# A change to a kernel

A Trainium2 kernel in raw Bass. Each change is traced through the code before it is run; then its result is given, and at the end why.

## The inputs

From the reference program:

~~~python
kernel_name = 'mk_gps_d2_gnn_r16_1d46fa'
~~~

The reference program's inputs, by name, type and shape:

~~~text
x: float32 [3125, 256]
src: int32 [100000]
dst: int32 [100000]
L0_gnn_W_ae: float32 [256, 512]
L0_gnn_b_ae: float32 [512]
L0_gnn_W1: float32 [512, 512]
L0_gnn_b1: float32 [512]
L0_gnn_W2: float32 [512, 256]
L0_gnn_b2: float32 [256]
L0_mix_Wq: float32 [256, 256]
L0_mix_Wkv: float32 [512, 256]
L0_mix_Wproj: float32 [256, 256]
L0_mix_bproj: float32 [256]
L0_ffn_W_gat: float32 [256, 16]
L0_ffn_att_src: float32 [4, 4]
L0_ffn_att_dst: float32 [4, 4]
L0_ffn_b_gat: float32 [16]
L0_ffn_ln_gamma: float32 [16]
L0_ffn_ln_beta: float32 [16]
L0_ffn_W1: float32 [4, 256, 512]
L0_ffn_b1: float32 [4, 512]
L0_ffn_W2: float32 [4, 512, 256]
L0_ffn_b2: float32 [4, 256]
L0_ffn_edge_index: int32 [2, 65536]
L1_gnn_W1: float32 [256, 256]
L1_gnn_W2: float32 [256, 256]
L1_mix_Wqkv: float32 [768, 256]
L1_mix_bqkv: float32 [768]
L1_mix_Wproj: float32 [256, 256]
L1_mix_bproj: float32 [256]
L1_mix_temperature: float32 [1, 8, 1, 1]
L1_ffn_Wr: float32 [256, 8]
L1_ffn_br: float32 [8]
L1_ffn_W1: float32 [8, 256, 256]
L1_ffn_b1: float32 [8, 256]
L1_ffn_g1: float32 [8, 256]
L1_ffn_be1: float32 [8, 256]
L1_ffn_m1: float32 [8, 256]
L1_ffn_v1: float32 [8, 256]
L1_ffn_W2: float32 [8, 256, 256]
L1_ffn_b2: float32 [8, 256]
L1_ffn_g2: float32 [8, 256]
L1_ffn_be2: float32 [8, 256]
L1_ffn_m2: float32 [8, 256]
L1_ffn_v2: float32 [8, 256]
L1_ffn_Wo: float32 [8, 256, 256]
L1_ffn_bo: float32 [8, 256]
~~~

## The kernel

This version passes the check below. Parts that the changes do not touch are left out, as marked.

~~~python
from contextlib import ExitStack, contextmanager
import concourse.bass as bass
from concourse import mybir
ALU = mybir.AluOpType
ACT = mybir.ActivationFunctionType
F32 = mybir.dt.float32
F32R = mybir.dt.float32r
BF16 = mybir.dt.bfloat16
FP16 = mybir.dt.float16
I32 = mybir.dt.int32
I16 = mybir.dt.int16
AX = mybir.AxisListType
RMAX = bass.bass_isa.ReduceOp.max
ds = bass.ds
# ... lines 15 to 17 left out
P = N // T
G = 5
TG = T // G
# ... lines 21 to 27 left out
GW = T * 25
# ... lines 29 to 33 left out
EXACT = 256.0
# ... lines 35 to 38 left out
SLOTS = 128
LISTROWS = ELIST // SLOTS + 125 + 1
LIST2 = LISTROWS * SLOTS
OWNERS = 125
DROPPED = 4095
PIECE = 16
# ... lines 45 to 53 left out
ACCS = 20
# ... lines 55 to 64 left out
X = DH + 1
def graph_kernel(nc, a, out):
    with ExitStack() as top:
# ... lines 68 to 79 left out
        ps = top.enter_context(nc.psum_tensor("ps", [128, 8, 512], F32))
        psflat = ps[:].rearrange("p b n -> p (b n)")
        adjacency = dram("adjacency", (T, 128, N))
        ranges_dram = dram("ranges_dram", (OWNERS, 2))
# ... lines 84 to 97 left out
        many_edges = keep("many_edges", [1, 1], I32)
# ... lines 99 to 166 left out
        code = sorting.enter_context(nc.sbuf_tensor("edge_code", [128, EW], F32))
        with ExitStack() as phase:
            def s(name, shape, dt=F32):
                return phase.enter_context(nc.sbuf_tensor(name, shape, dt))
            neg_group = s("neg_group", [128, OWNERS])
            col_iota = s("col_iota", [128, GW], I16)
            own_ident = s("own_ident", [128, TG, P + 1], BF16)
            loop_blocks = s("loop_blocks", [128, T - 1 + TG * GW], BF16)
            src_low = s("src_low", [128, CHUNKS_PAD])
            edge_key = s("edge_key", [128, CHUNKS_PAD])
            ranges_row = s("ranges_row", [1, OWNERS, 4], I32)
            with ExitStack() as prep, nc.Block() as block:
                def q(name, shape, dt=F32):
                    return prep.enter_context(nc.sbuf_tensor(name, shape, dt))
# ... lines 181 to 196 left out
                ranges_f = q("ranges_f", [1, OWNERS, 2])
                runs_sum = q("runs_sum", [1, OWNERS])
                runs_row = q("runs_row", [1, OWNERS])
# ... lines 200 to 230 left out
                def _(sp):
# ... lines 232 to 246 left out
                    sp.dma_start(ranges_dram, rng[0:OWNERS, :]).then_inc(range_out, 16)
# ... lines 248 to 257 left out
                def _(pool):
# ... lines 259 to 264 left out
                    iota(neg_group[:], [[-4096, OWNERS]], 0, 0)
                    iota(col_iota[:], [[1, GW]], 0, 0)
# ... lines 267 to 274 left out
                    nc.gpsimd.affine_select(out=tri[:], in_=tri[:], compare_op=ALU.is_gt, fill=0.0, base=0,
# ... lines 276 to 279 left out
                    nc.gpsimd.affine_select(out=loop_code[:], in_=loop_code[:], compare_op=ALU.is_gt, fill=0.0, base=N,
# ... lines 281 to 285 left out
                def _(pe):
                    for kind, edge_rows in enumerate((own_in_rows, local_in_rows, val_in_rows)):
                        pe.wait_ge(owned, kind + 1)
                        for i, (b, n) in enumerate(ROW_BLOCKS):
                            last = nc.tensor.transpose(psflat[:, kind * 1024 + b:kind * 1024 + b + n],
# ... lines 291 to 293 left out
                def _(act):
                    act.wait_ge(owned, 1)
                    nc.scalar.activation(row_parts[0][:], own_in_rows[:], ACT.Copy).then_inc(parts_out, 1)
                    for kind, edge_rows in enumerate((high_in_rows, low_in_rows)):
                        act.wait_ge(halved, kind + 1)
                        nc.scalar.activation(row_parts[1 + kind][:], edge_rows[:], ACT.Copy).then_inc(parts_out, 1)
                    for kind, to in enumerate((own_of, local_of)):
                        act.wait_ge(turned, kind + 1)
                        nc.scalar.activation(to[:], psflat[:, kind * 1024:kind * 1024 + EW], ACT.Copy)
                @block.vector
                def _(dve):
                    step = Steps(dve, dve_step)
                    def quotient(out, in_, d):
                        step(nc.vector.tensor_scalar(out, in_, -(d - 1) / 2, 1.0 / d, ALU.add, ALU.mult))
                        step(nc.vector.tensor_scalar(out, out, ROUND, ROUND, ALU.add, ALU.subtract))
                    dve.wait_ge(landed, 96)
                    dve.wait_ge(made, 12)
                    step(nc.vector.memset(own_ident[:], 0.0))
                    for k in range(TG):
                        own_cols = slice(k * OWN, (k + 1) * OWN)
                        step(nc.vector.tensor_copy(own_ident[:, k, own_cols], ident[:, own_cols]))
                    step(nc.vector.tensor_scalar(srcf[:], src_i[:], float(N - 1), None, ALU.min))
                    step(nc.vector.tensor_copy(dstf[:], dst_i[:]))
                    quotient(src_hi[:], srcf[:], P)
                    quotient(dst_hi[:], dstf[:], OWN)
                    step(nc.vector.tensor_scalar(neg_hi[:], dst_hi[:], -1.0, None, ALU.mult))
                    dve.sem_inc(keyed, 1)
                    step(nc.vector.scalar_tensor_tensor(src_low[:], src_hi[:], float(-P), srcf[:], ALU.mult, ALU.add))
                    step(nc.vector.scalar_tensor_tensor(edge_key[:], dstf[:], float(T), src_hi[:], ALU.mult, ALU.add))
                    step(nc.vector.scalar_tensor_tensor(edge_key[:], dst_hi[:], float(4096 - OWN * T), edge_key[:],
                                                        ALU.mult, ALU.add))
                    dve.wait_ge(reduced, 2)
                    step(nc.vector.tensor_scalar(touched[:], chunk_nmin[:], neg_col[:], None, ALU.is_ge))
                    step(nc.vector.scalar_tensor_tensor(touched[:], chunk_max[:], tile_col[:], touched[:],
                                                        ALU.is_ge, ALU.mult))
                    step(nc.vector.scalar_tensor_tensor(work[:], touched[:], -4096.0, chunk_iota[:],
                                                        ALU.mult, ALU.add))
                    step(nc.vector.tensor_reduce(rng[:, 0:1], work[:], AX.X, ALU.min))
                    step(nc.vector.tensor_scalar(rng[:, 0:1], rng[:, 0:1], 4096.0, float(CHUNKS), ALU.add, ALU.min))
                    step(nc.vector.scalar_tensor_tensor(work[:], chunk_iota[:], 1.0, touched[:], ALU.add, ALU.mult))
                    step(nc.vector.tensor_reduce(last[:], work[:], AX.X, ALU.max))
                    step(nc.vector.tensor_tensor(last[:], last[:], rng[:, 0:1], ALU.subtract))
                    step(nc.vector.tensor_scalar(last[:], last[:], 1.0 / RUN, (RUN - 1) / (2.0 * RUN), ALU.mult, ALU.add))
                    step(nc.vector.tensor_scalar(last[:], last[:], ROUND, ROUND, ALU.add, ALU.subtract))
                    step(nc.vector.tensor_scalar(rng[:, 1:2], last[:], 1.0, None, ALU.max))
                    dve.sem_inc(ranged, 1)
                    step(nc.vector.tensor_scalar(esrc[:], esrc_i[:], float(N - 1), None, ALU.min))
                    step(nc.vector.tensor_scalar(edst[:], edst_i[:], float(DROPPED), None, ALU.min))
                    quotient(own_in_rows[:], edst[:], OWN)
                    dve.sem_inc(owned, 1)
                    step(nc.vector.scalar_tensor_tensor(local_in_rows[:], own_in_rows[:], float(-OWN), edst[:],
                                                        ALU.mult, ALU.add))
                    dve.sem_inc(owned, 1)
                    step(nc.vector.tensor_scalar(val_in_rows[:], esrc[:], HERE, None, ALU.add))
                    dve.sem_inc(owned, 1)
                    quotient(high_in_rows[:], edst[:], DST_SPLIT)
                    dve.sem_inc(halved, 1)
                    step(nc.vector.scalar_tensor_tensor(low_in_rows[:], high_in_rows[:], float(-DST_SPLIT), edst[:],
                                                        ALU.mult, ALU.add))
                    dve.sem_inc(halved, 1)
                    dve.wait_ge(turned, 3)
                    dve.wait_ge(loops_marked, 1)
                    step(nc.vector.tensor_copy(code[:], psflat[:, 2048:2048 + EW]))
                    step(nc.vector.tensor_tensor(code[:, 0:LOOP_CHUNKS], code[:, 0:LOOP_CHUNKS], loop_code[:], ALU.add))
                    step(nc.vector.tensor_copy(code_i[:], code[:]))
                    step(nc.vector.tensor_copy(code[:], code_i[:].bitcast(FP16)))
                    step(nc.vector.tensor_scalar(pair_iota[:], part_iota[:], DST_SPLIT - 0.5, float(-DST_SPLIT), ALU.is_ge, ALU.mult))
                    step(nc.vector.tensor_tensor(pair_iota[:], pair_iota[:], part_iota[:], ALU.add))
                    dve.wait_ge(range_in, 16)
                    step(nc.vector.tensor_copy(ranges_row[:, :, 0], ranges_f[:, :, 0]))
                    step(nc.vector.tensor_copy(ranges_row[:, :, 1], ranges_f[:, :, 1]))
                    step(nc.vector.tensor_copy(runs_row[:], ranges_f[:, :, 1]))
                    step(nc.vector.tensor_tensor_scan(runs_sum[:], runs_row[:], runs_row[:], 0.0, ALU.add, ALU.max))
                    step(nc.vector.tensor_tensor(ranges_row[:, :, 2], runs_sum[:], runs_row[:], ALU.subtract))
                    step(nc.vector.tensor_copy(ranges_row[:, :, 3], runs_sum[:]))
            with ExitStack() as build, nc.Block() as block:
                def q(name, shape, dt=F32):
                    return build.enter_context(nc.sbuf_tensor(name, shape, dt))
                hot_src = q("hot_src", [128, RUN, P + 1], BF16)
                hot_key = q("hot_key", [128, RUN, GW], BF16)
                group_key = q("group_key", [128, TG, CHUNKS_PAD])
                counts = q("counts", [128, TG, GW])
                degree_part = q("degree_part", [T, N])
# ... lines 377 to 385 stand in the diff
                most_reduced = sem("deg_most_reduced")
                prepared = sem("counts_zeroed")
                hot_ready = sem("hot_ready")
                keys_made = sem("group_keys_made")
                keys_used = sem("group_keys_used")
                squared = sem("src_squared")
                act_hot_ready = sem("act_hot_ready")
                hot_used = sem("hot_used")
                group_out = sem("group_out")
                stored = [sem(f"adj_stored{k}") for k in range(TG)]
                parts_in = sem("degree_parts")
# ... lines 397 to 404 stand in the diff
                        ranges_row[0:1, ds(group, 1), :].rearrange("a g n -> a (g n)"), engines=[engine])
                    return (nc.s_assert_within(values[0], 0, CHUNKS, skip_runtime_bounds_check_because=why),
                            nc.s_assert_within(values[1], 1, CHUNKS // RUN + 1, skip_runtime_bounds_check_because=why),
                            values[2] & 0xFFFF,
                            values[3] & 0xFFFF)
                @block.gpsimd
                def _(pool):
                    with pool.Fori(0, T) as tile:
                        for k in range(TG):
                            group = tile * TG + k
                            first, runs, _, _ = ranges_of(mybir.EngineType.Pool, group)
                            alone(pool, keys_used, group + 1)
                            with pool.Fori(0, runs) as i:
                                chunk = nc.s_assert_within(
                                    first + i * RUN, 0, CHUNKS_PAD - RUN, skip_runtime_bounds_check_because=(
                                        "a group's runs end with its last chunk, or a run after the first"))
                                nc.gpsimd.tensor_tensor(group_key[:, k, ds(chunk, RUN)], edge_key[:, ds(chunk, RUN)],
                                                        neg_group[:, ds(group, 1)].to_broadcast([128, RUN]), ALU.add).then_inc(keys_made, 1)
                    pool.wait_ge(most_ready, 2)
                    nc.gpsimd.partition_all_reduce(deg_all[:], deg_most[:], 128, RMAX).then_inc(most_reduced, 1)
                @block.vector
                def _(dve):
# ... lines 427 to 434 stand in the diff
                            first, runs, before, _ = ranges_of(mybir.EngineType.DVE, group)
                            with dve.Fori(0, runs) as i:
                                for j in range(RUN):
                                    chunk = nc.s_assert_within(
                                        first + i * RUN + j, 0, CHUNKS_PAD - 1, skip_runtime_bounds_check_because=(
                                            "a group's runs end with its last chunk, or a run after the first"))
                                    n = before + i
                                    dve.wait_ge(hot_used, n * RUN + (j + 1))
                                    if j < RUN - 1:
                                        nc.vector.tensor_scalar(hot_src[:, j, 0:P], col_iota[:, 0:P],
                                                                src_low[:, ds(chunk, 1)], None, ALU.is_equal)
                                    if j == 0:
                                        dve.wait_ge(keys_made, n + 1)
                                    nc.vector.tensor_scalar(hot_key[:, j, :], col_iota[:], group_key[:, k, ds(chunk, 1)],
                                                            None, ALU.is_equal).then_inc(hot_ready, 1)
                            alone(dve, hot_ready, before * RUN + 1)
                            dve.sem_inc(keys_used, 1)
                    dve.wait_ge(parts_in, 16)
                    nc.vector.tensor_reduce(degree_row[:], degree_part[:].rearrange("t (d s) -> t d s", s=T), AX.X,
                                            ALU.add).then_inc(parts_summed, 1)
                    dve.wait_ge(sqrt_ready, 1)
# ... lines 456 to 464 stand in the diff
                    with pe.Fori(0, T) as tile:
                        for k in range(TG):
                            group = tile * TG + k
                            _, runs, before, _ = ranges_of(mybir.EngineType.PE, group)
                            sums = psflat[0:P + 1, SUM_BANK[k] * 512:SUM_BANK[k] * 512 + GW]
                            pe.wait_ge(group_out, group + (TG + 1 - SUM_BACK[k]))
                            for b, e in ((0, 512), (512, GW)):
                                nc.tensor.matmul(sums[:, b:e], own_ident[0:P, k, :],
                                                 loop_blocks[0:P, ds(tile * -1 + (T - 1 + k * GW + b), e - b)],
                                                 start=True, stop=True, skip_group_check=True)
                            with pe.Fori(0, runs) as i:
                                for j in range(RUN):
                                    pe.wait_ge(hot_ready, (before + i) * RUN + (j + 1))
                                    if j == RUN - 1:
                                        pe.wait_ge(act_hot_ready, before + i + 2)
                                    for b, e in ((0, 512), (512, GW)):
                                        last = nc.tensor.matmul(sums[:, b:e], hot_src[:, j, :], hot_key[:, j, b:e],
                                                                start=False, stop=True, skip_group_check=True)
                                    last.then_inc(hot_used, 1)
                    pe.wait_ge(parts_summed, 1)
                    nc.tensor.transpose(ps[0:P, 7, 0:T], degree_row[:], ident[0:T, 0:T]).then_inc(deg_ready, 1)
# ... lines 486 to 492 stand in the diff
                    def make_sources(group):
                        first, runs, before, upto = ranges_of(mybir.EngineType.Activation, group)
                        with act.Fori(0, runs) as i:
                            act.wait_ge(act_hot_ready, before + i + 1)
                            chunk = nc.s_assert_within(
                                first + i * RUN + (RUN - 1), 0, CHUNKS_PAD - 1, skip_runtime_bounds_check_because=(
                                    "a group's runs end with its last chunk, or a run after the first"))
                            nc.scalar.activation(apart_sq[:], col_iota[:, 0:P], ACT.Square,
                                                 bias=src_low[:, ds(chunk, 1)], scale=-1.0).then_inc(squared, 1)
                            act.wait_ge(squared, before + i + 1)
                            act.wait_ge(hot_used, (before + i) * RUN + RUN)
                            nc.scalar.activation(hot_src[:, RUN - 1, 0:P], apart_sq[:], ACT.Relu,
                                                 bias=ones[:, 0:1], scale=-1.0).then_inc(act_hot_ready, 1)
                        return upto
                    def take_out(tile, k, upto):
# ... lines 508 to 519 stand in the diff
                        for k in range(TG):
                            make_sources(tile * TG + k + 1)
                            _, _, _, upto = ranges_of(mybir.EngineType.Activation, tile * TG + k)
                            take_out(tile, k, upto)
                    for k in range(TG):
                        if k < TG - 1:
                            make_sources((T - 1) * TG + k + 1)
                        _, _, _, upto = ranges_of(mybir.EngineType.Activation, (T - 1) * TG + k)
                        take_out(T - 1, k, upto)
                    act.wait_ge(deg_ready, 1)
                    nc.scalar.activation(deg_sqrt[:], ps[0:P, 7, 0:T], ACT.Sqrt, bias=ones[0:P, 0:1]).then_inc(sqrt_ready, 1)
                @block.sync
                def _(sp):
                    with sp.Fori(0, T) as tile:
                        for k in range(TG):
                            alone(sp, group_out, tile * TG + (k + TG + 1))
                            sp.dma_start(adjacency[ds(tile, 1), :, k * GW:(k + 1) * GW].rearrange("a p n -> (a p) n"),
                                         counts[:, k, :]).then_inc(stored[k], 16)
                    for k in range(TG):
                        sp.wait_ge(stored[k], T * 16 + 16)
                    sp.dma_start(degree_part[:], adjacency[:, P, :]).then_inc(parts_in, 16)
                    sp.wait_ge(parts_in, 16)
        class FoldedWeights:
            def __init__(self, w, b, stack, flat):
                self.w, self.b = w, b
                self.w_ae = flat[:, 0:2 * HID].rearrange("p (c n) -> p c n", c=2)
                self.w_aeT = flat[:, 2 * HID:4 * HID].rearrange("p (k n) -> p k n", k=4)
                self.w1 = flat[:, 4 * HID:8 * HID].rearrange("p (k n) -> p k n", k=4)
                self.b_ae = stack.enter_context(nc.sbuf_tensor("b_ae", [128, 4], F32))
                self.landed = sem("fold_landed")
                self.turned = sem("fold_turned")
                self.turned_out = sem("fold_turned_out")
                self.folded = sem("folded")
                self.folded_out = sem("folded_out")
            def load(self, sp):
                with nc.allow_non_contiguous_dma(reason="biases as columns"):
                    for dst, src in ((self.w_ae, weight(a["L0_gnn_W_ae"])), (self.b_ae, column_chunks("L0_gnn_b_ae")),
                                     (self.w1, weight(a["L0_gnn_W1"]))):
                        sp.dma_start(dst[:], src).then_inc(self.landed, 16)
            def tensor(self, pe):
                pe.wait_ge(self.landed, 48)
                for c in range(2):
                    for k in range(4):
                        last = nc.tensor.transpose(ps[:, 5 + c, k * 128:(k + 1) * 128],
                                                   self.w_ae[:, c, k * 128:(k + 1) * 128], ident[:])
                    last.then_inc(self.turned, 1)
                pe.wait_ge(self.turned_out, 2)
                for c in range(2):
                    for k in range(4):
                        last = nc.tensor.matmul(ps[:, 5 + c, :], self.w_aeT[:, k, c * 128:(c + 1) * 128], self.w1[:, k, :],
                                                start=(k == 0), stop=(k == 3))
                    last.then_inc(self.folded, 1)
                for k in range(4):
                    last = nc.tensor.matmul(ps[0:1, 7, :], self.b_ae[:, k:k + 1], self.w1[:, k, :], start=(k == 0),
                                            stop=(k == 3))
                last.then_inc(self.folded, 1)
            def evict(self, act):
                for c in range(2):
                    act.wait_ge(self.turned, c + 1)
                    nc.scalar.activation(self.w_aeT[:, :, c * 128:(c + 1) * 128],
                                         ps[:, 5 + c, :].rearrange("p (k n) -> p k n", k=4),
                                         ACT.Copy).then_inc(self.turned_out, 1)
                for c in range(2):
                    act.wait_ge(self.folded, c + 1)
                    nc.scalar.activation(self.w[:, c, :], ps[:, 5 + c, :], ACT.Copy).then_inc(self.folded_out, 1)
                act.wait_ge(self.folded, 3)
                nc.scalar.activation(self.b[:], ps[0:1, 7, :], ACT.Copy).then_inc(self.folded_out, 1)
        with sorting, nc.Block() as block:
            def q(name, shape, dt=F32):
                return sorting.enter_context(nc.sbuf_tensor(name, shape, dt))
            own_in = [q(f"own_in{i}", [128, PIECE * 128], BF16) for i in range(2)]
            pair_in = [q(f"pair_in{i}", [128, PIECE * 128], BF16) for i in range(2)]
# ... lines 592 to 795 left out
            def _(act):
                folded.evict(act)
                with act.Fori(0, PIECES // 2) as two:
                    for i in range(2):
                        piece = two * 2 + i
                        alone(act, counted, piece + 3)
                        nc.scalar.activation(chunk_counts[:, 0:OWN, ds(piece * PIECE, PIECE)],
                                             ps[:, 4 + i, 0:PIECE * OWN].rearrange("p (c d) -> p d c", d=OWN),
                                             ACT.Copy).then_inc(counts_out, 1)
                for f in range(OWN // FIVE):
                    act.wait_ge(scanned, f + 1)
                    nc.scalar.activation(upto_hi[:, f * FIVE:(f + 1) * FIVE, :].rearrange("p d c -> p (d c)"),
                                         upto[f % 2][:], ACT.Copy).then_inc(hi_out, 1)
                def take_same(piece, i, four):
                    alone(act, matched, piece * 4 + (four + 9))
                    nc.scalar.activation(same[i][:, four * 4:four * 4 + 4, :].rearrange("p c e -> p (c e)"),
                                         ps[:, four, :], ACT.Relu, bias=minus1[:]).then_inc(same_out, 1)
                def make_slots(piece, i, four):
                    act.wait_ge(act_slots, piece * (PIECE // 2) + (PIECE + four * 2))
                    for k in range(2):
                        c = four * 4 + 2 * k + 1
                        nc.scalar.activation(slot_sq[:, k, :], row_iota[:, 0:SLOTS], ACT.Square, bias=slot_of[i][:, c:c + 1],
                                             scale=-1.0).then_inc(slots_squared, 1)
                    for k in range(2):
# ... lines 820 to 822 left out
                        nc.scalar.activation(slot_hot[:, c % RING, :], slot_sq[:, k, :], ACT.Relu,
                                             bias=code[:, ds(piece * PIECE + c, 1)],
# ... lines 825 to 849 left out
                nc.scalar.activation(list_codes, psflat[:, 6 * 512:6 * 512 + LISTROWS], ACT.Copy).then_inc(codes_out, 1)
                act.wait_ge(list_back, 1)
                whole = LISTROWS // 128
                nc.scalar.activation(list_turned[:, 0:whole, :].rearrange("p r s -> p (r s)"), psflat[:, 0:whole * 128],
                                     ACT.Copy).then_inc(list_back_out, 1)
                nc.scalar.activation(list_turned[0:LISTROWS % 128, whole, :], psflat[0:LISTROWS % 128, whole * 128:whole * 128 + 128],
                                     ACT.Copy).then_inc(list_back_out, 1)
            @block.vector
            def _(dve):
# ... lines 859 to 880 left out
                step(nc.vector.tensor_scalar(drop[:], own_of[:], OWNERS - 0.5, float(2 * LISTROWS), ALU.is_ge, ALU.mult))
# ... lines 882 to 892 left out
                for f in range(OWN // FIVE):
# ... lines 894 to 897 left out
                    step(nc.vector.tensor_copy(ends2[0:OWNERS, f * FIVE:(f + 1) * FIVE],
                                               upto[f % 2][0:OWNERS, :].rearrange("p (d c) -> p d c", c=EW)[:, :, EW - 1]))
# ... lines 900 to 905 left out
                step(nc.vector.tensor_copy(blocks2[0:OWNERS, :], blocks[0:OWNERS, :]))
# ... lines 907 to 909 left out
                step(nc.vector.tensor_copy(start2[0:OWNERS, :], ps[0:OWNERS, 3, 0:1]))
# ... lines 911 to 925 left out
                def pick(piece, i):
# ... lines 927 to 932 left out
                    step(nc.vector.tensor_reduce(pos[i][:], picked[:], AX.X, ALU.add))
# ... lines 934 to 997 left out
        def layer_norm(tag, xnT, parts=None, spill=False, pool_program=None, load=None):
            with ExitStack() as phase, nc.Block() as block:
# ... lines 1000 to 1081 left out
                def _(act):
# ... lines 1083 to 1085 left out
                    for t in range(T + 1 if parts else 0):
                        if t < T:
                            act.wait_ge(xs_ready, t + 1)
                            nc.scalar.activation(third(0, t), xs[:, t % TG, :], ACT.Copy,
                                                 scale=dinv[:, t:t + 1]).then_inc(first_out, 1)
                            nc.scalar.activation(scaled(t), xs[:, t % TG, :], ACT.Copy,
                                                 scale=dinv[:, t:t + 1]).then_inc(whole_out, 1)
                        if t >= 1:
                            b = t - 1
                            act.wait_ge(left_out, b + 1)
                            nc.scalar.activation(third(1, b), parts.left[:, b % TG, :],
                                                 ACT.Copy).then_inc(second_out, 1)
                            act.wait_ge(transposed, b + (TG + 1))
                            nc.scalar.activation(xnT[:, :, b * P:(b + 1) * P],
                                                 ps[:, b % TG, 0:2 * P].rearrange("p (c n) -> p c n", c=2),
                                                 ACT.Copy).then_inc(copied, 1)
                    if not parts:
                        with act.Fori(0, G) as g:
                            for j in range(TG):
                                t = g * TG + j
                                alone(act, transposed, t + (TG + 1))
                                nc.scalar.activation(xnT[:, :, ds(t * P, P)],
                                                     ps[:, j, 0:2 * P].rearrange("p (c n) -> p c n", c=2),
                                                     ACT.Copy).then_inc(copied, 1)
# ... lines 1110 to 1129 left out
        def aggregate_feed(tag, phase, parts, ahead, given=()):
# ... lines 1131 to 1156 left out
            def begin(pe):
                pe.sem_inc(summed, TG)
                pe.wait_ge(padded, count)
                return pe.value_load(many_edges[0:1, 0:1], min_val=0, max_val=1)
# ... lines 1161 to 1181 left out
        def aggregate_and_transpose(tag, parts, aggT, sT, ahead):
            width = C + 1
            with ExitStack() as phase, nc.Block() as block:
# ... lines 1185 to 1203 left out
                def _(act):
                    act.sem_inc(taken, TG)
                    with act.Fori(0, G) as g:
                        for j in range(TG):
                            t = g * TG + j
                            alone(act, summed, t + (TG + 1))
                            nc.scalar.activation(rowsb[:, j, 0:width], ps[0:P, j, 0:width], ACT.Copy,
# ... lines 1211 to 1262 left out
        with ExitStack() as layer:
# ... lines 1264 to 1266 left out
            with ExitStack() as conv:
# ... lines 1268 to 1276 left out
                with ExitStack() as phase, nc.Block() as block:
# ... lines 1278 to 1318 left out
                    def _(act):
                        act.wait_ge(landed, 32)
                        act.sem_inc(piece_out, 2)
                        with act.Fori(0, G) as g:
                            piece = 0
                            for first, n in HALVES:
                                for m in range(4):
                                    act.wait_ge(piece_done, g * 8 + (piece + 1))
                                    nc.scalar.activation(h1T[:, m, first:first + n], ps[:, piece % 2, 0:n], ACT.Sigmoid,
                                                         bias=b1[:, m:m + 1]).then_inc(piece_out, 1)
# ... lines 1329 to 1378 left out
            with ExitStack() as mix:
# ... lines 1380 to 1383 left out
                with ExitStack() as phase, nc.Block() as block:
# ... lines 1385 to 1406 left out
                    prepared = sem("mix0_prepared")
# ... lines 1408 to 1453 left out
                    def _(act):
                        with act.Fori(0, G) as g:
                            piece = 0
                            for first, n in HALVES:
                                for m in range(2):
                                    act.wait_ge(q_done, g * 4 + (piece + 1))
                                    nc.scalar.activation(neg[:, piece, 0:n], ps[:, piece % 2, 0:n], ACT.Relu,
# ... lines 1461 to 1465 left out
                            for j in range(TG):
                                act.wait_ge(kv_done, g * TG + (j + 1))
                                nc.scalar.activation(kneg[:, j, :], ps[0:P, KV_BANK[j], 0:C], ACT.Relu,
                                                     scale=-1.0).then_inc(kv_step, 1)
                                nc.scalar.activation(vx[:, j, 0:C], ps[0:P, KV_BANK[j], C:2 * C],
                                                     ACT.Copy).then_inc(kv_step, 1)
# ... lines 1472 to 1576 left out
        with ExitStack() as layer:
# ... lines 1578 to 1588 left out
            with ExitStack() as phase, nc.Block() as block:
# ... lines 1590 to 1633 left out
                def _(act):
                    act.sem_inc(piece_out, 2)
                    with act.Fori(0, G) as g:
                        for half, (first, n) in enumerate(HALVES):
                            act.wait_ge(piece_done, g * 2 + (half + 1))
                            nc.scalar.activation(hT[:, first:first + n], ps[0:16, half, 0:n],
                                                 ACT.Copy).then_inc(piece_out, 1)
                @block.vector
                def _(dve):
# ... lines 1643 to 1652 left out
                    for side in range(2):
                        step(nc.vector.tensor_tensor(prod[:], table[:, :, 0:16],
                                                     att[:, side:side + 1, :].to_broadcast([P, T, 16]), ALU.mult))
                        step(nc.vector.tensor_reduce(table[:, :, 16 + 4 * side:20 + 4 * side],
                                                     prod[:].rearrange("p t (h e) -> p t h e", e=4), AX.X, ALU.add))
# ... lines 1658 to 1665 left out
                    for out, in_ in zip(by_tiers(0), in_tiers(table)):
                        step(nc.vector.tensor_copy(out, in_))
                    for out, in_, part in zip(in_tiers(left), in_tiers(table), by_tiers(0)):
                        step(nc.vector.tensor_tensor(out, in_, part, ALU.subtract))
                    for out, in_ in zip(by_tiers(1), in_tiers(left)):
                        step(nc.vector.tensor_copy(out, in_))
                    for out, in_, part in zip(by_tiers(2), in_tiers(left), by_tiers(1)):
                        step(nc.vector.tensor_tensor(out, in_, part, ALU.subtract))
            with ExitStack() as routed:
                sums_got = routed.enter_context(nc.sbuf_tensor("sums_got", [128, OWN, ACCS], F32))
                with ExitStack() as phase, nc.Block() as block:
# ... lines 1677 to 1683 left out
                    over = s("over", [128, 1])
# ... lines 1685 to 1720 left out
                    sums = s("gsums", [128, ACCS, SLOTS + 1])
# ... lines 1722 to 1746 left out
                    def ask(dve, step):
                        step(nc.vector.tensor_tensor(over[:], block_f[:], blocks2[:], ALU.is_ge))
                        step(nc.vector.tensor_tensor(row_f[:], start2[:], block_f[:], ALU.add))
                        step(nc.vector.scalar_tensor_tensor(row_f[:], over[:], float(2 * LISTROWS), row_f[:],
# ... lines 1751 to 1779 left out
                    def choose(dve, step, b, q, two, i):
                        for k, (first, many) in enumerate(TRIPLES):
# ... lines 1782 to 1788 left out
                            step(nc.vector.tensor_reduce(fetched[:, q, at, :], chosen[:, 0:many, :, :], AX.X, ALU.add))
# ... lines 1790 to 1801 left out
                    def sum_up(dve, step, b, q, whole_blocks):
                        step(nc.vector.tensor_tensor(over[:], block_g[:], blocks2[:], ALU.is_ge))
                        step(nc.vector.tensor_tensor(row_out_f[:], start2[:], block_g[:], ALU.add))
                        step(nc.vector.scalar_tensor_tensor(row_out_f[:], over[:], float(2 * LISTROWS), row_out_f[:],
# ... lines 1806 to 1836 left out
                        for n in range(ACCS):
                            h = n // 4 if n < 16 else n - 16
                            term = terms[:, n, :] if n < 16 else weight_in[:, h, :]
                            step(nc.vector.tensor_tensor_scan(sums[:, n, 1:SLOTS + 1], decay[:, h, :], term,
                                                              sums[:, n, 0:1], ALU.mult, ALU.add))
                        step(nc.vector.tensor_copy(sums[:, :, 0:1], sums[:, :, SLOTS:SLOTS + 1]))
                        dve.wait_ge(out_stored, b * 16 + 16)
                        step(nc.vector.tensor_copy(row_out_i[:], row_out_f[:]))
                        step(nc.vector.tensor_copy(sums_out[:], sums[:, :, 1:SLOTS + 1].rearrange("p n s -> p s n")))
                        dve.sem_inc(out_ready, 1)
                    @block.vector
                    def _(dve):
# ... lines 1849 to 1871 left out
                        clear((sums, 0.0), (sums_out, 0.0), (row_out_f, float(2 * LISTROWS)))
# ... lines 1873 to 2065 left out
                    def _(act):
# ... lines 2067 to 2075 left out
                        def expert(e, start, stop):
                            with act.Fori(start, stop) as g:
                                piece = 0
                                for first, n in HALVES:
                                    for m in range(4):
                                        alone(act, piece_done, g * 8 + (e * (8 * G) + piece + 1))
                                        nc.scalar.activation(hT[:, m, first:first + n], ps[:, piece % 2, 0:n], ACT.Gelu,
                                                             bias=b1[:, e:e + 1, m]).then_inc(piece_out, 1)
                                        piece += 1
                                for j in range(TG):
                                    alone(act, rows_stored[j], g * 16 + (e * (16 * G) + 16))
                                    alone(act, rows_done, g * TG + (e * T + j + 1))
                                    nc.scalar.activation(rows_y[:, j, :], ps[0:P, Y_BANK[j], 0:C],
                                                         ACT.Copy).then_inc(rows_out, 1)
                        def keep_key(b):
                            alone(act, key_back, b + 2)
                            alone(act, key_stored, b * 16 + 16)
                            nc.scalar.activation(key_turned[:], ps[0:TURNED, 7, 0:128], ACT.Copy).then_inc(key_out, 1)
# ... lines 2094 to 2115 left out
                with ExitStack() as own, nc.Block() as gates_block:
                    def q(name, shape, dt=F32):
                        return own.enter_context(nc.sbuf_tensor(name, shape, dt))
# ... lines 2119 to 2162 left out
                    def _(dve):
# ... lines 2164 to 2175 left out
                        step(nc.vector.tensor_reduce(mean[:], feat[:], AX.X, ALU.add))
# ... lines 2177 to 2179 left out
                        step(nc.vector.tensor_reduce(gvar[:], dev[:], AX.X, ALU.add))
# ... lines 2181 to 2187 left out
                        step(nc.vector.tensor_reduce(marks[:], feat[:].rearrange("p d (h e) -> p d e h", e=4), AX.X, ALU.add))
# ... lines 2189 to 2196 left out
                        step(nc.vector.tensor_reduce(best[:], marks[:], AX.X, ALU.max))
# ... lines 2198 to 2202 left out
                        step(nc.vector.tensor_reduce(best[:], odds[:], AX.X, ALU.add))
# ... lines 2204 to 2230 left out
        with ExitStack() as layer:
# ... lines 2232 to 2238 left out
            with ExitStack() as conv:
                aggT = conv.enter_context(nc.sbuf_tensor("aggT1", [128, 2, N], F32))
                aggregate_parts_and_transpose("agg1a", parts, aggT, ahead_a)
                with ExitStack() as phase, nc.Block() as block:
# ... lines 2243 to 2280 left out
                    def _(act):
                        act.sem_inc(piece_out, 2)
                        with act.Fori(0, G) as g:
                            piece = 0
                            for first, n in HALVES:
                                for m in range(2):
                                    act.wait_ge(piece_done, g * 4 + (piece + 1))
                                    nc.scalar.activation(hT[:, m, first:first + n], ps[:, piece % 2, 0:n],
                                                         ACT.Relu).then_inc(piece_out, 1)
# ... lines 2290 to 2319 left out
            with ExitStack() as mix:
# ... lines 2321 to 2337 left out
                with ExitStack() as phase, nc.Block() as block:
# ... lines 2339 to 2396 left out
                    def _(pool):
# ... lines 2398 to 2408 left out
                        for n, (col, group, factor) in enumerate(((0, 0, 0.5), (1, 0, 0.5), (1, 1, QS ** 2), (2, 2, 0.5),
                                                                  (2, 3, QS ** 2))):
                            nc.gpsimd.memset(factors[group * DH:(group + 1) * DH, col:col + 1],
# ... lines 2412 to 2487 left out
                    def _(act):
                        with act.Fori(0, G) as g:
                            for j in range(TG):
# ... lines 2491 to 2494 left out
                                nc.scalar.activation(v1[:, j, :, 1:X],
                                                     ps[0:P, 5 + j % 2 * 2, 0:C].rearrange("p (h e) -> p h e", h=HEADS),
                                                     ACT.Copy)
                                for heads, groups in ((slice(0, 6), slice(0, 2)), (slice(6, HEADS), slice(2, 3))):
                                    two = (heads.stop - heads.start) // (groups.stop - groups.start)
                                    last = nc.scalar.activation(
                                        v_apart[:, j, groups, :].rearrange("p a (b w) -> p a b w", w=4 * X)[:, :, 0:two, 1:X],
                                        ps[0:P, 5 + j % 2 * 2, heads.start * DH:heads.stop * DH].rearrange(
                                            "p (a b e) -> p a b e", b=two, e=DH), ACT.Copy)
# ... lines 2504 to 2509 left out
                        for bank, many in enumerate((3, 3, 3, 2)):
                            nc.scalar.activation(kv_rows[0:many * X, bank, :], ps[0:many * X, bank, :],
                                                 ACT.Copy).then_inc(kv_rows_out, 1)
                        nc.scalar.activation(value_sum[:], ps[0:P, 7, 0:HEADS * X], ACT.Copy, scale=QS ** 4 / N)
                        act.wait_ge(kv_turned, 1)
                        for h in range(3):
                            to, sums = kv_of_head(h)
                            nc.scalar.activation(to[:, 0, :], sums[:, 0, :], ACT.Copy, scale=factors[:, 0:1])
                            nc.scalar.activation(to[:, 1:4, :], sums[:, 1:4, :], ACT.Copy, scale=1.0 / N)
                        act.wait_ge(kv_turned, 4)
                        for two in range(HEADS // 2):
                            for h in range(2):
                                nc.scalar.activation(scores_kv[:, two, (8 + h) * X:(9 + h) * X],
                                                     ps[:, 0, (2 * two + h) * X:(2 * two + h + 1) * X], ACT.Copy,
                                                     scale=factors[:, 1 + h:2 + h])
                    @block.vector
                    def _(dve):
# ... lines 2527 to 2545 left out
                        with step.loop(G, 6 * TG) as g:
                            for j in range(TG):
                                t = g * TG + j
                                dve.wait_ge(sq_ready, t + 1)
                                nc.vector.tensor_reduce(ss[:, j, :], sq[:].rearrange("p (h d) -> p h d", d=DH),
                                                        AX.X, ALU.add).then_inc(ss_ready, 1)
# ... lines 2552 to 2572 left out
                        for h in range(3, HEADS):
                            dve.wait_ge(kv_turned, h // 3 + 1)
                            to, sums = kv_of_head(h)
                            nc.vector.tensor_scalar(to[:, 0, :], sums[:, 0, :], factors[:, 0:1], None, ALU.mult)
                            nc.vector.tensor_scalar(to[:, 1:4, :], sums[:, 1:4, :], 1.0 / N, None, ALU.mult)
                with ExitStack() as phase, nc.Block() as block:
# ... lines 2579 to 2647 left out
                    def _(act):
                        act.sem_inc(phiT_out, 3)
                        with act.Fori(0, G) as g:
                            for i in range(TG * FOURS):
                                alone(act, turned, g * (TG * FOURS) + (i + 1 + 5 * FOURS))
                                alone(act, used, g * (TG * FOURS) + (i + 1))
                                nc.scalar.activation(phiT[:, i % 3, :, :].rearrange("p k n -> p (k n)"),
                                                     ps[:, i % 3, 0:4 * P], ACT.Copy).then_inc(phiT_out, 1)
                    @block.vector
                    def _(dve):
# ... lines 2658 to 2679 left out
                        def group(g, last):
# ... lines 2681 to 2687 left out
                        with step.loop(G - 1, 2 * TG) as g:
                            group(g, False)
                        group(G - 1, True)
                with ExitStack() as phase, nc.Block() as block:
# ... lines 2692 to 2736 left out
                    def _(act):
                        act.sem_inc(attT_out, 2)
                        with act.Fori(0, G) as g:
                            for j in range(TG):
                                act.wait_ge(turned, g * TG + (j + TG + 1))
                                nc.scalar.activation(attT[:, j, :, :].rearrange("p c n -> p (c n)"), ps[:, j % 3, 0:2 * P],
                                                     ACT.Copy).then_inc(attT_out, 1)
# ... lines 2744 to 2762 left out
        with ExitStack() as layer:
# ... lines 2764 to 2766 left out
            norm_shift = layer.enter_context(nc.sbuf_tensor("norm_shift", [128, 2, EXPERTS1, 2], F32))
# ... lines 2768 to 2786 left out
            with ExitStack() as phase, nc.Block() as block:
# ... lines 2788 to 2806 left out
                def _(sp):
                    for buf, name in zip(f_first, ("W1", "W2", "Wo")):
# ... lines 2809 to 2827 left out
                def _(act):
# ... lines 2829 to 2832 left out
                    with act.Fori(0, G) as g:
                        for half, (first, n) in enumerate(HALVES):
                            act.wait_ge(piece_done, g * 2 + (half + 1))
                            nc.scalar.activation(logitT[:, first:first + n], ps[0:EXPERTS1, half, 0:n], ACT.Identity,
                                                 bias=br[:, 0:1]).then_inc(piece_out, 1)
# ... lines 2838 to 2840 left out
                def _(dve):
# ... lines 2842 to 2861 left out
                    step(nc.vector.tensor_reduce(best[:], logits[:], AX.X, ALU.max))
# ... lines 2863 to 2865 left out
                    step(nc.vector.tensor_reduce(total[:], odds[:], AX.X, ALU.add))
                    step(nc.vector.reciprocal(best[:], total[:]))
                    step(nc.vector.tensor_tensor(shares[:], odds[:], of_node(best[:]), ALU.mult))
            with ExitStack() as phase, nc.Block() as block:
                def s(name, shape, dt=F32):
                    return phase.enter_context(nc.sbuf_tensor(name, shape, dt))
                w1, w2, wo = ([first, s(f"{n}_1", [128, 2, C])] for n, first in zip(("f1", "f2", "fo"), f_first))
# ... lines 2873 to 2933 left out
                def _(act):
                    act.sem_inc(piece_out, 2)
                    with act.Fori(0, EXPERTS1) as e:
                        with act.Fori(0, G) as g:
                            piece = 0
                            for stage, hT in enumerate((h1T, h2T)):
                                for first, n in HALVES:
                                    for m in range(2):
                                        alone(act, piece_done, e * (8 * G) + g * 8 + (piece + 1))
                                        nc.scalar.activation(hT[:, m, first:first + n], ps[:, piece % 2, 0:n], ACT.Relu,
                                                             scale=norm_scale[:, stage, ds(e, 1), m],
                                                             bias=norm_shift[:, stage, ds(e, 1), m]).then_inc(piece_out, 1)
# ... lines 2946 to 2994 left out
~~~

## The check

Each version is built for the chip and then run in the instruction-level simulator with its race detector on. The run must end, and the outputs must be finite and agree with the reference within bounds. A version can fail by a data race, a semaphore race, a deadlock, NaN or inf, wrong values, a read of memory that it has not written, or a refusal by the build. The simulator fills memory that was never written with NaN and refuses most reads of bytes that still belong to an earlier tile.

## Change 1, to the kernel above

~~~diff
--- before.py
+++ after.py
@@ -377,9 +377,7 @@
                 degree_row = q("degree_row", [T, P])
                 deg_sqrt = q("deg_sqrt", [P, T])
                 apart_sq = q("src_apart_sq", [128, P], BF16)
-                over = q("pair_over", [128, OWNERS])
-                over_bias = q("pair_over_bias", [128, 1])
-                over_junk = q("pair_over_junk", [128, TG, GW], BF16)
+                row_edges = q("row_edges", [128, OWNERS])
                 deg_most = q("deg_most", [128, 1])
                 deg_all = q("deg_all", [128, 1])
                 most_ready = sem("deg_most_ready")
@@ -397,8 +395,8 @@
                 parts_summed = sem("degree_summed")
                 deg_ready = sem("deg_ready")
                 sqrt_ready = sem("sqrt_ready")
-                SUM_BANK = (0, 2, 4, 0, 2)
-                SUM_BACK = (2, 2, 5, 3, 3)
+                SUM_BANK = (0, 2, 4, 6, 2)
+                SUM_BACK = (5, 2, 5, 5, 3)
                 def ranges_of(engine, group):
                     why = "the ranges were clamped when they were made"
                     _, values = nc.values_load_multi_w_load_instructions(
@@ -427,8 +425,7 @@
                     dve.sem_inc(keys_used, TG - 1)
                     nc.vector.memset(counts[:], 0.0).then_inc(prepared, 1)
                     nc.vector.memset(hot_src[:], 1.0).then_inc(prepared, 1)
-                    nc.vector.memset(over_bias[:], -EXACT).then_inc(prepared, 1)
-                    dve.wait_ge(prepared, 3)
+                    dve.wait_ge(prepared, 2)
                     with dve.Fori(0, T) as tile:
                         for k in range(TG):
                             group = tile * TG + k
@@ -456,9 +453,9 @@
                     nc.vector.reciprocal(dinv[:], deg_sqrt[:])
                     nc.vector.memset(deg_most[:], 0.0).then_inc(most_ready, 1)
                     dve.wait_ge(most_ready, 1)
-                    nc.vector.tensor_reduce(deg_most[0:P, :], over[0:P, :], AX.X, ALU.max).then_inc(most_ready, 1)
+                    nc.vector.tensor_reduce(deg_most[0:P, :], row_edges[0:P, :], AX.X, ALU.max).then_inc(most_ready, 1)
                     dve.wait_ge(most_reduced, 1)
-                    nc.vector.tensor_scalar(many_edges[:], deg_all[0:1, :], 0.0, None, ALU.is_gt)
+                    nc.vector.tensor_scalar(many_edges[:], deg_all[0:1, :], EXACT, None, ALU.is_gt)
                 @block.tensor
                 def _(pe):
                     pe.sem_inc(hot_used, RUN)
@@ -486,7 +483,7 @@
                 @block.scalar
                 def _(act):
                     act.dma_start(xres[:], a["x"].rearrange("(t p) c -> p t c", p=P)).then_inc(x_landed, 16)
-                    act.wait_ge(prepared, 3)
+                    act.wait_ge(prepared, 2)
                     act.sem_inc(group_out, TG)
                     for k in range(TG):
                         act.sem_inc(stored[k], 16)
@@ -508,12 +505,9 @@
                         group = tile * TG + k
                         act.wait_ge(stored[k], tile * 16 + 16)
                         alone(act, hot_used, upto * RUN + RUN)
-                        nc.scalar.activation(over_junk[0:P, k, :],
-                                             psflat[0:P, SUM_BANK[k] * 512:SUM_BANK[k] * 512 + GW],
-                                             ACT.Relu, bias=over_bias[0:P, :], accum_out=over[0:P, ds(group, 1)])
                         nc.scalar.activation(counts[0:P + 1, k, :],
                                              psflat[0:P + 1, SUM_BANK[k] * 512:SUM_BANK[k] * 512 + GW],
-                                             ACT.Copy).then_inc(group_out, 1)
+                                             ACT.Copy, accum_out=row_edges[0:P + 1, ds(group, 1)]).then_inc(group_out, 1)
                     act.sem_inc(act_hot_ready, 1)
                     make_sources(0)
                     with act.Fori(0, T - 1) as tile:
~~~

### Trace

1. The diff, hunk by hunk.
- Hunk 1: drops `over`, `over_bias`, `over_junk`; adds `row_edges` [128, OWNERS] fp32.
- Hunk 2: `SUM_BANK` (0,2,4,0,2) becomes (0,2,4,6,2); `SUM_BACK` (2,2,5,3,3) becomes (5,2,5,5,3). Touches PSUM banks 6 and 7 and the PE wait on `group_out`.
- Hunk 3: drops the memset of `over_bias`; the DVE wait on `prepared` goes from 3 to 2.
- Hunk 4: the `deg_most` reduce reads `row_edges[0:P]`; the `many_edges` threshold becomes `EXACT`.
- Hunk 5: the ACT wait on `prepared` goes from 3 to 2.
- Hunk 6: drops the Relu ACTIVATE; the Copy into `counts` gains `accum_out=row_edges[0:P + 1, ds(group, 1)]` and keeps `.then_inc(group_out, 1)`.

2. Sizes. OWNERS = 125 groups = T·TG with TG = T // 5, so T = 25, TG = 5, GW = 625. `adjacency` rows hold N = TG·GW = 3125, so P = 125 and P + 1 = 126 partitions. A sum of 625 fp32 columns covers its bank and 113 columns of the next: k = 0..4 use banks 0-1, 2-3, 4-5, 6-7, 2-3. For k = 3 the columns are 3072..3696, inside the 4096 of `psflat`. SBUF shrinks by `over_junk` and `over_bias`.

3. `prepared`. Two memsets remain, `counts` and `hot_src`, each +1. DVE and ACT both wait for 2, the final value, reached only when both are complete.

4. Does PE overwrite a bank pair before ACT has read it? `act.sem_inc(group_out, TG)` seeds 5; `take_out` of group g brings it to g + 6. PE waits `group + (TG + 1 - SUM_BACK[k])`, which means group − SUM_BACK[k] has been taken out.
- k = 0, banks 0-1: only k = 0 uses them, previous user 5 back; SUM_BACK 5. Group 0 waits 1 (seed), group 5 waits 6 (group 0 out).
- k = 1, banks 2-3: previous user is k = 4 of the earlier tile, 2 back. Group 1 waits 5 (seed), group 6 waits 10 (group 4 out).
- k = 2: 5 back. Group 62 waits 63, which is group 57 out.
- k = 3, banks 6-7: 5 back. Group 3 waits 4, group 8 waits 9 (group 3 out), group 123 waits 124 (group 118 out).
- k = 4: previous user k = 1, 3 back. Group 4 waits 7 (group 1 out), group 124 waits 127 (group 121 out).
Each wait names exactly the last reader of its pair. `group_out` has one source, ACT, so each value has one meaning. The waits for k = 0 and k = 3 became weaker, so no new cycle arises. Neighbouring groups never share a pair (0,2,4,6,2,0,2…), so ACT's read of g and PE's writes for g + 1 lie in different banks.

5. First use of banks 6-7. The earlier block wrote `psflat` at kind·1024 for kinds 0..2, and it is a separate `nc.Block()`. Each group opens with `start=True` matmuls over columns 0:512 and 512:625, one per bank, on partitions 0..125, so every byte ACT reads was written and the written-bits are reset per bank.

6. Bank 7 has a second user: `nc.tensor.transpose(ps[0:P, 7, 0:T], degree_row[:], ...)`. Can it collide with ACT's read of group 123 (bank 7, columns 0..112)? It follows `pe.wait_ge(parts_summed, 1)`. That comes from the reduce after `dve.wait_ge(parts_in, 16)`; the `degree_part` DMA follows `sp.wait_ge(stored[k], T * 16 + 16)` for every k; the store of tile 24, k = 3 follows `alone(sp, group_out, 24*5 + 3 + 5 + 1)` = 129 = 123 + 6. The chain orders the transpose after the last read of bank 7. The Sqrt read of `ps[0:P, 7, 0:T]` waits on `deg_ready`.

7. Who writes `row_edges` before it is read? Column g, partitions 0..125, by the accumulator output of group g, for g = 0..124: all 125 columns. The reduce reads `row_edges[0:P, :]`, all written. It stands after `dve.wait_ge(sqrt_ready, 1)`, raised by the Sqrt ACTIVATE, the last ACT instruction of the block, and after `dve.wait_ge(parts_in, 16)`, which by step 6 follows `group_out` = 130, the increment of the instruction that carries the last accumulator write. The read is ordered behind all writes. Different groups write different columns.

8. What went with the removed Relu? It had no wait and no increment of its own; `act.wait_ge(stored[k], tile * 16 + 16)` and `alone(act, hot_used, upto * RUN + RUN)` stay and now stand directly before the Copy. The body of `alone` is left out. The Copy's read of the sums follows all of the group's matmuls, and its write to `counts[:, k, :]` follows the previous tile's store. The Copy's neighbours on ACT are the Square and Relu of `make_sources`, which touch `apart_sq` and `hot_src` only.

9. Is `ACT.Copy` with `accum_out` a legal operand set? The Trainium skill, "ScalarE activation tables: per-element evaluation and per-set limits", states that the accumulator output adds the fp32 results along the free dimension and works the same whichever table is read. It also warns that Copy gets its own operand handling in the compiler back end, without saying what that covers. The accumulator is fp32, in SBUF, shape [126, 1], matching the 126 partitions of input and output, with the same dynamic column `ds(group, 1)` the old one had. The printed lines show no illegal operand; a refusal tied to Copy stays a residual risk.

10. Values. Before, `many_edges` was 1 when a single count in rows 0..124 exceeded 256. Now `row_edges[p, g]` is the sum of 625 non-negative counts of source row p in group g, exact in fp32, and the flag is 1 when any such sum exceeds 256. A count above 256 makes its sum exceed 256, so the new flag is set whenever the old one was. Row 125, the degree row from the ones column of `hot_src`, is excluded by `[0:P]`. Partitions 125..127 of `deg_most` hold the memset 0. The flag stays 0 or 1, within `value_load(..., min_val=0, max_val=1)`. A group covers 25 destinations and a row covers 25 sources (one per source tile); a sum above 256 needs over 256 edges among 625 pairs. The code that branches on the flag (lines 1161 onward) is left out. `counts` itself gets the same values as before.

11. Weighing. The new bank schedule closes for every k, the semaphore counts agree, and `row_edges` is fully written before its one read. The riskiest new access is the k = 3 sum reaching into bank 7 beside the degree transpose, closed by `pe.wait_ge(parts_summed, 1)` through the `stored[k]` waits. Remaining risks, in order of meeting: the build refusing an accumulator output on Copy, then a flag that differs on these inputs. Neither follows from the printed lines, so the version is expected to pass.

Verdict before the run: it passes the check (chance of passing: 77 in 100).

### Result

The version passed the check. It also gave the right result on a Trainium2 chip.

## Why change 1 passed

A near version failed with a data race:

~~~text
PsumBankConflict: PSUM bank conflict (core 0): Activation READ(ps) and the earlier PE WRITE(ps) both use PSUM bank 1, partitions 0-31, and nothing orders them: the earlier instruction is PE instruction #222 and engine Activation is only synchronized with PE instructions through #219.
Prior Instruction I-1187 :  PE Matmult wait:S[hot_ready]>=R[PE_tmp_1184] out=[dt.float32@ps_set+625:[[4096, 126], [1, 399]]] in=[dt.bfloat16@hot_key_set+625:[[2500, 128], [1, 399]], dt.bfloat16@hot_src_set+126:[[504, 128], [1, 126]]] start_tensor_calc=False stop_tensor_calc=True tile_size=(128, 128) tile_position=(0, 0) 
[cut]
~~~

From that version to this one (the hunks that bear on the fault; 4 others are left out):

~~~diff
--- before.py
+++ after.py
@@ -398,8 +396,6 @@
                 deg_ready = sem("deg_ready")
                 sqrt_ready = sem("sqrt_ready")
-                SUM_AT = (0, GW, 2 * GW, 3 * GW, 5 * 512)
-                def in_banks(k):
-                    cuts = [0] + [n - SUM_AT[k] for n in range(0, 4096, 512) if SUM_AT[k] < n < SUM_AT[k] + GW] + [GW]
-                    return list(zip(cuts[:-1], cuts[1:]))
+                SUM_BANK = (0, 2, 4, 6, 2)
+                SUM_BACK = (5, 2, 5, 5, 3)
                 def ranges_of(engine, group):
                     why = "the ranges were clamped when they were made"
@@ -469,7 +464,7 @@
                             group = tile * TG + k
                             _, runs, before, _ = ranges_of(mybir.EngineType.PE, group)
-                            sums = psflat[0:P + 1, SUM_AT[k]:SUM_AT[k] + GW]
-                            pe.wait_ge(group_out, group + 1)
-                            for b, e in in_banks(k):
+                            sums = psflat[0:P + 1, SUM_BANK[k] * 512:SUM_BANK[k] * 512 + GW]
+                            pe.wait_ge(group_out, group + (TG + 1 - SUM_BACK[k]))
+                            for b, e in ((0, 512), (512, GW)):
                                 nc.tensor.matmul(sums[:, b:e], own_ident[0:P, k, :],
                                                  loop_blocks[0:P, ds(tile * -1 + (T - 1 + k * GW + b), e - b)],
@@ -480,5 +475,5 @@
                                     if j == RUN - 1:
                                         pe.wait_ge(act_hot_ready, before + i + 2)
-                                    for b, e in in_banks(k):
+                                    for b, e in ((0, 512), (512, GW)):
                                         last = nc.tensor.matmul(sums[:, b:e], hot_src[:, j, :], hot_key[:, j, b:e],
                                                                 start=False, stop=True, skip_group_check=True)
@@ -511,10 +506,7 @@
                         act.wait_ge(stored[k], tile * 16 + 16)
                         alone(act, hot_used, upto * RUN + RUN)
-                        nc.scalar.activation(over_junk[0:P, k, :],
-                                             psflat[0:P, SUM_AT[k]:SUM_AT[k] + GW],
-                                             ACT.Relu, bias=over_bias[0:P, :], accum_out=over[0:P, ds(group, 1)])
                         nc.scalar.activation(counts[0:P + 1, k, :],
-                                             psflat[0:P + 1, SUM_AT[k]:SUM_AT[k] + GW],
-                                             ACT.Copy).then_inc(group_out, 1)
+                                             psflat[0:P + 1, SUM_BANK[k] * 512:SUM_BANK[k] * 512 + GW],
+                                             ACT.Copy, accum_out=row_edges[0:P + 1, ds(group, 1)]).then_inc(group_out, 1)
                     act.sem_inc(act_hot_ready, 1)
                     make_sources(0)
~~~

The weakest place is the PSUM layout of the five 625-column sums, where PE accumulates later groups while ACT reads an earlier one. The rule is in the Trainium skill, "PSUM — Partial Sum Buffer": two engines on one bank × quadrant collide even at different columns. `SUM_BANK = (0, 2, 4, 6, 2)` starts each sum on a bank edge, so the pairs are 0-1, 2-3, 4-5, 6-7 and 2-3. `pe.wait_ge(group_out, group + (TG + 1 - SUM_BACK[k]))` holds PE until the pair's previous user, 5, 2, 5, 5 or 3 groups back, has been read out.

The near version packed the sums with `SUM_AT = (0, GW, 2 * GW, 3 * GW, 5 * 512)`. There k = 0 covers columns 0..624 and k = 1 starts at 625, both in bank 1. I-1187 writes `ps_set+625`, 399 columns (1024 − 625), the first piece of k = 1. The message does not print the Activation read; only k = 0 and k = 1 reach bank 1, and the read-out of k = 1 waits on `hot_used` for its own matmuls, which leaves the read-out of k = 0. PE's wait `group + 1` covers only the group 5 back. This version waits the same value for k = 0, 2 and 3, which is safe because no other k touches those pairs.

Bank 7 is shared with the degree transpose, which `pe.wait_ge(parts_summed, 1)` orders after the last read.

The trace in hindsight. Step 4 decided it, with step 6 for bank 7; their counts hold (group 6 waits 10, group 124 waits 127, the store of group 123 waits 129).

Step 8 is false twice. "neighbours on ACT are the Square and Relu": `if k < TG - 1` skips `make_sources` at the end, so the Copy of group 124 stands between the Copy of group 123 and the Sqrt. "`apart_sq` and `hot_src` only": they also read `col_iota`, `src_low` and `ones`. Neither bears on the outcome.

Steps 2, 5, 6, 8 and 10 rested in part on left-out lines (the sizes, the body of `alone`, the use of the flag). The build and the chip run settle step 9: Copy accepts `accum_out`. Step 10's wider flag gave right values on these inputs; other inputs are not run.

To carry over. When accumulators wider than one PSUM bank are moved, list the banks each one covers rather than its columns. Check that PE's wait names the last reader of every such bank, including a later transpose into it.
